# Gather index preparation shared between GpSimd and VectorE, and score-matmul placement in the last table tile

A Trainium2 kernel in raw Bass, reviewed for correctness before it was run.

## The reference

~~~python
import numpy as np
import jax
import jax.numpy as jnp
def _softmax(x, axis=-1):
    return jax.nn.softmax(x, axis=axis)
def _gelu(x):
    return jax.nn.gelu(x, approximate=True)
def _silu(x):
    return jax.nn.silu(x)
def _sigmoid(x):
    return jax.nn.sigmoid(x)
def _layernorm(x, axis=-1, eps=1e-05):
    m = jnp.mean(x, axis=axis, keepdims=True)
    v = jnp.var(x, axis=axis, keepdims=True)
    return (x - m) / jnp.sqrt(v + eps)
def _scatter_add(tgt, idx, src, axis=0):
    return tgt.at[idx].add(src)
def _segment_sum(src, seg, n):
    return jax.ops.segment_sum(src, seg, n)
kernel_name = 'mk_gnn_resnorm_d1_gnn_r32_f15448'
def setup_inputs(seed: int=0):
    np.random.seed(seed)
    _w = jnp.asarray
    def _rec_inputs():
        import jax
        import jax.numpy as jnp
        _gk = jax.random.key(seed)
        x = -0.0001126 + 1 * jax.random.normal(jax.random.fold_in(_gk, 1), (3125, 256), jnp.float32)
        src = jax.random.randint(jax.random.fold_in(_gk, 2), (50000,), 0, 3125, jnp.int32)
        dst = jax.random.randint(jax.random.fold_in(_gk, 3), (50000,), 0, 3125, jnp.int32)
        _o = jnp.argsort(dst, stable=True)
        src = src[_o]
        dst = dst[_o]
        edge_type_8 = jax.random.randint(jax.random.fold_in(_gk, 12), (50000,), 0, 8, jnp.int32)
        return (x, src, dst, edge_type_8)
    x, src, dst, edge_type_8 = _rec_inputs()
    def _L0_gnn_setup():
        import jax, jax.numpy as jnp
        import numpy as np
        N, E, R, H, D = (30000, 9375, 8, 8, 32)
        IN_F = 256
        NEG_SLOPE = 0.2
        key = jax.random.key(seed)
        k = jax.random.split(key, 6)
        x = jax.random.normal(k[0], (N, IN_F), dtype=jnp.float32)
        W = jax.random.normal(k[1], (R, H * D, IN_F), dtype=jnp.float32) * 0.05
        attn_src = jax.random.normal(k[2], (H, D), dtype=jnp.float32) * 0.1
        attn_dst = jax.random.normal(k[3], (H, D), dtype=jnp.float32) * 0.1
        edge_index = jax.random.randint(k[4], (2, E), 0, N, dtype=jnp.int64) if jax.config.read('jax_enable_x64') else jax.random.randint(k[4], (2, E), 0, N, dtype=jnp.int32)
        edge_type = jax.random.randint(k[5], (E,), 0, R, dtype=edge_index.dtype)
        return dict(x=x, W=W, attn_src=attn_src, attn_dst=attn_dst, edge_index=edge_index, edge_type=edge_type)
    _L0_gnn_all = _L0_gnn_setup()
    _L0_gnn_in = {k: v for k, v in _L0_gnn_all.items() if k in ('W', 'attn_src', 'attn_dst')}
    del _L0_gnn_all
    return {'x': x, 'src': src, 'dst': dst, 'edge_type_8': edge_type_8, 'L0_gnn_W': _L0_gnn_in['W'], 'L0_gnn_attn_src': _L0_gnn_in['attn_src'], 'L0_gnn_attn_dst': _L0_gnn_in['attn_dst']}
def reference(x, src, dst, edge_type_8, L0_gnn_W, L0_gnn_attn_src, L0_gnn_attn_dst):
    import jax
    import jax.numpy as jnp
    def _L0_gnn_ref(x, W, attn_src, attn_dst, edge_index, edge_type):
        import jax, jax.numpy as jnp
        import numpy as np
        N, E, R, H, D = (30000, 9375, 8, 8, 32)
        IN_F = 256
        NEG_SLOPE = 0.2
        n = x.shape[0]
        r = W.shape[0]
        h, d = attn_src.shape
        h_all = jnp.einsum('nf,rof->rno', x, W).reshape(r, n, h, d)
        src, dst = (edge_index[0], edge_index[1])
        h_src = h_all[edge_type, src]
        h_dst = h_all[edge_type, dst]
        scores = jnp.einsum('ehd,hd->eh', h_src, attn_src) + jnp.einsum('ehd,hd->eh', h_dst, attn_dst)
        scores = jnp.where(scores > 0, scores, NEG_SLOPE * scores)
        amax = jnp.maximum(jax.ops.segment_max(scores, dst, num_segments=n), 0.0)
        w = jnp.exp(scores - amax[dst])
        denom = jax.ops.segment_sum(w, dst, num_segments=n) + 1e-12
        w = w / denom[dst]
        msg = h_src * w[..., None]
        out = jax.ops.segment_sum(msg, dst, num_segments=n)
        return out.reshape(n, h * d)
    edge_index = jnp.stack([src, dst])
    x = _layernorm(x + _L0_gnn_ref(x, L0_gnn_W, L0_gnn_attn_src, L0_gnn_attn_dst, edge_index, edge_type_8), axis=-1)
    return x
_drawn_inputs = setup_inputs
def setup_inputs(seed=0):
    import zlib
    import numpy as np
    out = dict(_drawn_inputs(seed))
    spreads = {}
    factors = {}
    for name, (base, spread) in spreads.items():
        noise = np.random.default_rng([zlib.crc32(name.encode()), seed]).standard_normal(out[name].shape)
        drawn = base * np.exp(spread * noise) if base else spread * noise
        out[name] = jnp.asarray(drawn.astype(out[name].dtype))
    for name, factor in factors.items():
        out[name] = (out[name] * factor).astype(out[name].dtype)
    return out
~~~

## The kernel before

This version passed the check below.

Parts that the change does not touch are left out, as marked.

~~~python
import numpy as np
N, F = 3125, 256
R, H, D = 8, 8, 32
E = 50000
NEG_SLOPE = 0.2
DENOM_EPS = 1e-12
LN_EPS = 1e-5
P = 128
KT = F // P
WINDOWS = -(-N // P)
TAIL = N - (WINDOWS - 1) * P
EP = 125
T = 4
GE = EP * T
GROUPS = E // GE
STEPS = GROUPS - 1 + WINDOWS
Q = 4
QUADS = STEPS // Q
SLOTS = 3
ROW = F + H
HD = D + 1
GROW = ROW + H
C = 4
PRE = 5
PAD = 32
BIG = 1e30
SPRAY = EP // 16 * 16
TAIL_SPRAY = TAIL // 16 * 16
PARTS = [(0, 5), (5, 5), (10, 5), (15, 5), (20, 4), (24, 1)]
EARLY = 4
MAGIC = 0x5F3759DF
NEWTON = 3
assert GROUPS * GE == E and QUADS * Q == STEPS and PRE * WINDOWS == STEPS + 1
assert (QUADS - 1) % SLOTS == 0 and WINDOWS % (2 * C) == 1
def gnn_kernel(nc, x, src, dst, etype, W, attn_src, attn_dst, out):
# ... lines 36 to 38 left out
    ALU = mybir.AluOpType
    ACT = mybir.ActivationFunctionType
# ... lines 41 to 45 left out
    AXX = mybir.AxisListType.X
    ds = bass.ds
    with ExitStack() as ctx:
        def sb(name, shape, dt=F32, c=ctx):
            return c.enter_context(nc.sbuf_tensor(name, shape, dt))
        def ps(name):
            return ctx.enter_context(nc.psum_tensor(name, [P, 512], F32))
        def sem(name):
            return ctx.enter_context(nc.semaphore(name))
        def dram(name, shape, dt=F32):
            return nc.dram_tensor(name, shape, dt, kind="Internal").ap()
# ... lines 57 to 84 left out
        WT = [sb(f"WT{l}", [P, KT, R * F], F32R, build) for l in "hl"]
        A = [sb(f"A{l}", [P, KT, 2 * H * R], F32R, build) for l in "hl"]
# ... lines 87 to 126 left out
        G = sb("G", [EP, SLOTS, Q * T, GROW])
# ... lines 128 to 136 left out
        M = sb("M", [P, 2, H])
# ... lines 138 to 196 left out
        TABS = 4
        SWEEPS = (WINDOWS - 1) // 2
        CHUNKS = (WINDOWS - 1) // C
        @block.sync
        def _(sp):
# ... lines 202 to 218 left out
            for k in range(Q):
                ks = slice(k * QUADS, (k + 1) * QUADS)
                for ps_ in (slice(0, SPRAY), slice(SPRAY, EP)):
                    sp.dma_start(rec[ps_, ks, :, :].rearrange("p s t c -> p s (t c)"),
                                 recs_d[ks, ps_].rearrange("s p c -> p s c")).then_inc(rec_in, 16)
            sp.wait_ge(tabs, TABS)
            for b, n in ((0, CHUNKS // 2 + 1), (1, CHUNKS // 2)):
                sp.wait_ge(chunk_st[b], 32 * n)
            def stage_scores(s, j, cond):
                w = sp.value_load(wtab[0:1, ds(s, 1)], min_val=0, max_val=WINDOWS - 1)
                if cond is not None:
                    sp.wait_ge(sd_mm, cond)
                sp.dma_start(sdw[:, j, :, :].rearrange("p a c -> p (a c)"),
                             sdst_d[ds(w, 1), :, :].rearrange("a p c -> p (a c)")).then_inc(sdw_in[j], 16)
            for j in range(PRE):
                stage_scores(j, j, None)
            with sp.Fori(1, WINDOWS - 1) as i:
                for j in range(PRE):
                    stage_scores(i * PRE + j, j, i * PRE + j + 1 - PRE)
            for j in range(PRE - 1):
                s = (WINDOWS - 1) * PRE + j
                stage_scores(s, j, s + 1 - PRE)
            sp.wait_ge(brks_out, 16)
            def breaks(q, b):
                for g_ in range(Q):
                    sp.dma_start(brk[g_ * PAD:g_ * PAD + H, b, :, :].rearrange("p a e -> p (a e)"),
                                 brks_d[ds(q * Q + g_, 1), :].to_broadcast([H, 2 * GE])).then_inc(brk_in[b], 16)
            def keep_acc(s, b):
                w = sp.value_load(wtab[0:1, ds(s, 1)], min_val=0, max_val=WINDOWS - 1)
                sp.wait_ge(acc_made, s + 3)
                sp.wait_ge(acc_st, s * 16 + 32)
                sp.dma_start(accW[:, ds(w, 1), :, :].rearrange("p a h d -> p (a h d)"), accS[:, b, :]).then_inc(acc_st, 16)
            sp.wait_ge(zeroed, 3)
            sp.wait_ge(acc_made, 2)
# ... lines 253 to 271 left out
            for c, (w0, n) in enumerate(PARTS):
                sp.wait_ge((o_act, o_pool, o_dve)[c // 2], w0 + n - PARTS[c // 2 * 2][0])
                if w0 + n < WINDOWS:
                    sp.dma_start(out[w0 * P:(w0 + n) * P, :].rearrange("(w p) f -> p w f", p=P), xres[:, w0:w0 + n, :]).then_inc(o_st, 16)
                else:
                    for lo, hi in ((0, TAIL_SPRAY), (TAIL_SPRAY, TAIL)):
                        sp.dma_start(out[w0 * P + lo:w0 * P + hi, :], xres[lo:hi, w0, :]).then_inc(o_st, 16)
            sp.wait_ge(o_st, 16 * (len(PARTS) + 1))
        @block.gpsimd
        def _(pool):
            nc.gpsimd.memset(ident[:, :], 0.0).then_inc(consts0, 1)
            nc.gpsimd.memset(headsel[:, :, :], 1.0).then_inc(consts0, 1)
            nc.gpsimd.iota(iota_row[:, :], pattern=[[1, P]], base=0, channel_multiplier=0).then_inc(consts, 1)
            nc.gpsimd.iota(iota_col[:, :], pattern=[[1, 1]], base=0, channel_multiplier=1).then_inc(consts, 1)
            nc.gpsimd.memset(ones[:, :], 1.0).then_inc(consts, 1)
            pool.wait_ge(consts0, 2)
            nc.gpsimd.affine_select(out=ident[:, :], in_=ident[:, :], compare_op=ALU.not_equal, fill=1.0,
                                    base=0, pattern=[[-1, P]], channel_multiplier=1).then_inc(consts, 1)
            nc.gpsimd.affine_select(out=headsel[:, :, :], in_=headsel[:, :, :], compare_op=ALU.is_ge, fill=0.0,
                                    base=0, pattern=[[P, 2], [-D, H]], channel_multiplier=1).then_inc(consts0, 1)
            pool.wait_ge(consts0, 3)
            nc.gpsimd.affine_select(out=headsel[:, :, :], in_=headsel[:, :, :], compare_op=ALU.is_ge, fill=0.0,
                                    base=D - 1, pattern=[[-P, 2], [D, H]], channel_multiplier=-1).then_inc(consts, 1)
            pool.wait_ge(flag_steps, 5)
            pool.wait_ge(edges_in, 64)
            flag = pool.value_load(unsorted[0:1, 0:1], min_val=0, max_val=GROUPS)
            with pool.If(flag):
# ... lines 299 to 302 left out
                bring(dst)
                nc.gpsimd.memset(before[:, :, :], 1.0).then_inc(before_made, 1)
                pool.wait_ge(before_made, 1)
                nc.gpsimd.affine_select(out=before[:, :, :], in_=before[:, :, :], compare_op=ALU.is_gt, fill=0.0,
                                        base=0, pattern=[[1, T], [-1, GE]], channel_multiplier=T).then_inc(before_made, 1)
                with pool.Fori(0, GROUPS) as i:
                    pool.wait_ge(row_used, i + 1)
                    pool.dma_start(rowb[:, :], dst.rearrange("(g e) -> g e", g=GROUPS)[ds(i, 1), :].to_broadcast([EP, GE])).then_inc(row_in, 16)
                for n, a in ((1, src), (2, etype)):
                    pool.wait_ge(column_used, n)
                    bring(a)
                pool.wait_ge(column_used, 4)
                with pool.Fori(0, GROUPS * T) as i:
                    nc.gpsimd.tensor_copy(place[:, :], places[:, ds(i, 1)]).then_inc(record_made, 1)
                    nc.gpsimd.tensor_copy(record[:, :], srt[:, ds(i, 1), :].rearrange("p a c -> p (a c)")).then_inc(record_made, 1)
                    pool.wait_ge(record_made, i * 2 + 2)
                    pool.nop(nofuse=True)
                    nc.gpsimd.indirect_dma_start(sorted_d, bass.IndirectOffsetOnAxis(ap=place[:, 0:1], axis=0), record[:, :], None).then_inc(sort_out, 16)
                    pool.wait_ge(sort_out, i * 16 + 16)
                    pool.nop(nofuse=True)
                back_rows = recS[0:GROUPS, 0:3 * GE]
                pool.dma_start(back_rows, sorted_d.rearrange("(g e) c -> g (e c)", g=GROUPS)).then_inc(sort_in, 16)
                pool.wait_ge(sort_in, 16 * 13)
                for m, a in enumerate((srcE, dstE, typE)):
                    nc.gpsimd.tensor_copy(a[:, :], back_rows.rearrange("g (e c) -> g e c", c=3)[:, :, m]).then_inc(back, 1)
                pool.wait_ge(back, 3)
            pool.nop(nofuse=True).then_inc(edges_ok, 1)
            pool.wait_ge(rec_out, 48)
            pool.wait_ge(gcol_made, 1)
            pool.nop(nofuse=True)
            for rows, table_d in ((dstS, dstrow_d), (recS, rec_d.rearrange("g p c -> g (p c)")), (brkS, brk_d)):
                nc.gpsimd.indirect_dma_start(rows[:, :], None, table_d,
                                             bass.IndirectOffsetOnAxis(ap=gcol[:, 0:1], axis=0)).then_inc(steps_in, 16)
            def stage(s, j, cond):
                if cond is not None:
                    pool.wait_ge(oht, cond)
                pool.dma_start(drow[:, j, :], dstrows_d[ds(s, 1), :].to_broadcast([P, GE])).then_inc(drow_in[j], 16)
            pool.wait_ge(dsts_out, 16)
            for j in range(PRE):
                stage(j, j, None)
            with pool.Fori(1, WINDOWS - 1) as i:
                for j in range(PRE):
                    stage(i * PRE + j, j, i * PRE + j + 1 - PRE)
            for j in range(PRE - 1):
                s = (WINDOWS - 1) * PRE + j
                stage(s, j, s + 1 - PRE)
            pool.wait_ge(rec_in, 32 * Q)
            for b, n in ((0, SWEEPS + 2), (1, SWEEPS)):
                pool.wait_ge(h_st[b], 16 * n)
            pool.wait_ge(sd_done, STEPS)
            def gather(q, z, cond, n=None):
                if n is not None:
                    for g in range(Q):
                        pool.wait_ge(gath[z][g], n)
                nc.gpsimd.tensor_copy(idx[:, z, :].rearrange("p (g t) -> p g t", g=Q),
                                      rec[:, ds(q * Q, Q), :, 0]).then_inc(idx_made, 1)
                pool.wait_ge(idx_made, q + 1)
                pool.nop(nofuse=True)
                for g in range(Q):
                    if cond is not None:
                        pool.wait_ge(p_mm, cond + g)
                        pool.nop(nofuse=True)
                    for t in range(T):
                        nc.gpsimd.indirect_dma_start(G[:, z, g * T + t, 0:ROW], None, table,
                                                     bass.IndirectOffsetOnAxis(ap=idx[:, z, g * T + t:g * T + t + 1], axis=0)).then_inc(gath[z][g], 16)
            for z in range(SLOTS):
                gather(z, z, None)
            with pool.Fori(1, QUADS // SLOTS) as i:
                for z in range(SLOTS):
                    gather(i * SLOTS + z, z, (i * SLOTS + z - SLOTS) * Q + 1, i * 16 * T)
            gather(QUADS - 1, 0, (QUADS - 1 - SLOTS) * Q + 1, (QUADS // SLOTS) * 16 * T)
            pool.wait_ge(xres_in, 32)
            for c in range(EARLY):
                w0, n = PARTS[c]
                cs = slice(w0, w0 + n)
                pool.wait_ge(rd_made, 2 * c + 2)
                a = accW[:, cs, :, 0:D].rearrange("p w h d -> p (w h) d")
                nc.gpsimd.tensor_tensor(a, a, rden[:, cs, :].rearrange("p w h -> p (w h)").unsqueeze(2).to_broadcast([P, n * H, D]),
                                        ALU.mult).then_inc(y_made, 1)
                pool.wait_ge(y_made, c + 1)
                x_ = xres[:, cs, :].rearrange("p w (h d) -> p (w h) d", h=H)
                nc.gpsimd.tensor_tensor(x_, a, x_, ALU.add).then_inc(ysum_made, 1)
            pool.wait_ge(shift_made, 1)
            for w in range(PARTS[2][0], PARTS[EARLY][0]):
                nc.gpsimd.tensor_scalar(xres[:, w, :], xres[:, w, :], rstd[:, w:w + 1], shift[:, w:w + 1], ALU.mult, ALU.add).then_inc(o_pool, 1)
        @block.tensor
        def _(pe):
            HI_LO = ((0, 0), (0, 1), (1, 0))
            pe.wait_ge(consts, 5)
            pe.wait_ge(flag_steps, 4)
            nc.tensor.matmul(psE[0][0:1, 2 * P:2 * P + 2], ones[0:GROUPS, 0:1], bad[:, :], start=True, stop=True).then_inc(bad_mm, 1)
            pe.wait_ge(w_in, 16 * R)
            pe.wait_ge(bd_made, 2)
            for r in range(R):
                if r == R // 2:
                    pe.wait_ge(cmp_made, 1)
                    nc.tensor.matmul(psE[0][:, 0:STEPS], ones[0:GROUPS, :], cmp[:, :], start=True, stop=True).then_inc(cnt_mm, 1)
                    nc.tensor.matmul(psE[0][0:STEPS, P:P + 1], cmp[:, :], ones[0:GROUPS, 0:1], start=True, stop=True).then_inc(cnt_mm, 1)
                for k in range(KT):
                    for a in range(2):
                        mm = nc.tensor.matmul(psE[1][:, (k * R + r) * 16:(k * R + r) * 16 + 16],
                                              Wnat[:, 2 * r + a, k * P:(k + 1) * P], Bd[:, a, :], start=a == 0, stop=a == 1)
            mm.then_inc(a_mm, 1)
            pe.wait_ge(a_lo, 4)
            pe.wait_ge(tabs, 1)
            pe.wait_ge(gcol_made, 1)
            def turn_W(c):
                if c >= 4:
                    pe.wait_ge(wt_lo, c - 3)
                for k in range(KT):
                    mm = nc.tensor.transpose(psH[c % 4][:, k * P:(k + 1) * P], Wnat[:, c, k * P:(k + 1) * P], ident[:, :])
                mm.then_inc(wt_mm, 1)
            def turn_x(n, b, cb, j):
                if not (isinstance(n, int) and n < 2):
                    pe.wait_ge(xt_lo, n - 1)
                for k in range(KT):
                    mm = nc.tensor.transpose(psX[b][:, k * P:(k + 1) * P], xin[:, cb, j, k * P:(k + 1) * P], ident[:, :])
                mm.then_inc(xt_mm, 1)
            def score(n, b, cb, j):
                pe.wait_ge(xt_lo, n + 1)
                if not (isinstance(n, int) and n < 2):
                    pe.wait_ge(sd_lo, n - 1)
                    pe.wait_ge(ssrc_out, n - 1)
# ... lines 426 to 429 left out
                mm.then_inc(sc_mm, 1)
            def chunk(c, cb, landed, tiles=C):
                pe.wait_ge(x_in[cb], landed)
                for j in range(tiles):
                    turn_x(c * C + j, j % 2, cb, j)
                    if isinstance(c, int) and c < 2:
                        turn_W((c * C + j) * 2)
                        turn_W((c * C + j) * 2 + 1)
                    if j:
                        score(c * C + j - 1, (j - 1) % 2, cb, j - 1)
                score(c * C + tiles - 1, (tiles - 1) % 2, cb, tiles - 1)
            chunk(0, 0, 16)
            chunk(1, 1, 16)
            with pe.Fori(1, CHUNKS // 2) as i:
                for cb in range(2):
                    chunk(i * 2 + cb, cb, i * 16 + 16)
            chunk(CHUNKS, 0, 16 * (CHUNKS // 2 + 1), 1)
            def sd_step(s, j, b, c, n):
                pe.wait_ge(sdw_in[j], n)
                pe.wait_ge(oht, s + 1)
                if c is not None:
                    pe.wait_ge(sdm_made, c)
                for t in range(T):
                    for m in range(3):
                        mm = nc.tensor.matmul(psE[b][0:EP, t * 64:t * 64 + 64],
                                              ohT[:, b, :].rearrange("p (e t) -> p t e", t=T)[:, t, :],
                                              sdw[:, j, m, :], start=m == 0, stop=m == 2)
                mm.then_inc(sd_mm, 1)
            def table_tile(i, b, landed, steps, hcond, first):
                pe.wait_ge(xT_in[b], landed)
                done = 0
                for c in range(4):
                    if hcond is not None:
                        pe.wait_ge(h_out, hcond + c)
                    for k in range(KT):
                        for m, (xp, wp) in enumerate(HI_LO):
                            mm = nc.tensor.matmul(psH[c][:, :], xT[:, b, xp, k, :], WT[wp][:, k, c * 512:c * 512 + 512],
                                                  start=k + m == 0, stop=k == KT - 1 and m == 2)
                    mm.then_inc(h_mm, 1)
                    for j in range(c, c + 1 + c // 3):
                        if j < steps:
                            sd_step(i * PRE + j, j, (b + j) % 2, None if first and j < 2 else i * PRE + j - 1, i * 16 + 16)
            pe.wait_ge(wt_lo, 2 * R)
            pe.wait_ge(ssrc_out, WINDOWS)
            pe.wait_ge(sd_lo, WINDOWS)
            table_tile(0, 0, 16, PRE, None, True)
            table_tile(1, 1, 16, PRE, 1, False)
            with pe.Fori(1, SWEEPS) as i:
                for b in range(2):
                    table_tile(i * 2 + b, b, i * 16 + 16, PRE, (i * 2 + b - 1) * 4 + 1, False)
            n = WINDOWS - 1
            table_tile(n, 0, 16 * (SWEEPS + 1), PRE - 1, (n - 1) * 4 + 1, False)
            def sums(q, g, z):
                s = q * Q + g
                pe.wait_ge(oh_made, s + 1)
                pe.wait_ge(msg_made, s + 1)
                pe.wait_ge(first_made, q + 1)
                if not (isinstance(q, int) and q == 0):
                    pe.wait_ge(scaled, s - 3)
                for t in range(T):
                    mm = nc.tensor.matmul(psP[g][:, 0:GROW], onehot[:, g % 2, t, :], G[:, z, g * T + t, :],
                                          start=t == 0, stop=t == T - 1)
                mm.then_inc(p_mm, 1)
            def turn_scores(q):
                pe.wait_ge(s4_made, q + 1)
                if not (isinstance(q, int) and q == 0):
                    pe.wait_ge(sT_out, q)
                for t in range(T):
                    mm = nc.tensor.transpose(psT[:, t * P:t * P + EP], s4[:, t, :, :].rearrange("p g h -> p (g h)"), ident[0:EP, 0:EP])
                mm.then_inc(sT_mm, 1)
            def turn_max(q):
                pe.wait_ge(mT_made, q + 1)
                if not (isinstance(q, int) and q == 0):
                    pe.wait_ge(first_made, q)
                for t in range(T):
                    mm = nc.tensor.transpose(psM[0:EP, t * P:(t + 1) * P], mT[:, :].rearrange("p (e t) -> p t e", t=T)[:, t, :], ident[:, :])
                mm.then_inc(m_mm, 1)
            def quad(q, z):
                sums(q - 1, 0, z)
# ... lines 509 to 515 left out
            turn_max(0)
            for q in range(1, SLOTS + 1):
                quad(q, q - 1)
            with pe.Fori(1, (QUADS - 1) // SLOTS) as i:
                for z in range(SLOTS):
                    quad(i * SLOTS + z + 1, z)
            for g in range(Q):
                sums(QUADS - 1, g, (QUADS - 1) % SLOTS)
        @block.scalar
        def _(act):
            def load_chunk(c, cb):
                act.dma_start(xin[:, cb, :, :], x[ds(c * C * P, C * P), :].rearrange("(j p) f -> p j f", p=P)).then_inc(x_in[cb], 16)
            for a, v in enumerate((attn_src, attn_dst)):
                act.dma_start(attn_col[:, a, :], v.rearrange("h d -> (h d)").rearrange("(a o) -> o a", a=2), allow_slow_non_contiguous=True).then_inc(attn_in, 16)
# ... lines 530 to 542 left out
            def keep_scores(n, b, cb, j):
                act.wait_ge(sc_mm, n + 1)
                nc.scalar.copy(sdo[:, cb, j, 0, :], psE[b][:, 320:384]).then_inc(sd_hi, 1)
                nc.scalar.copy(ssrc[:, ds(n, 1), :].rearrange("p a c -> p (a c)"), psE[b][:, 256:320]).then_inc(ssrc_out, 1)
            def store_chunk(c, cb, tiles=C):
                if tiles == C:
                    act.wait_ge(xt_lo, c * C + C)
                    act.dma_start(xT_d[ds(c * C, C), :, :].rearrange("j p c -> p j c"),
                                  xTs[:, cb, :, :, :].rearrange("p j a c -> p j (a c)").bitcast(F32)).then_inc(chunk_st[cb], 16)
                    act.wait_ge(sd_parts, (c * C + C) * 2)
                    act.dma_start(sdst_d[ds(c * C, C), :, :].rearrange("j p c -> p j c"),
                                  sdo[:, cb, :, :, :].rearrange("p j a c -> p j (a c)")).then_inc(chunk_st[cb], 16)
                else:
                    act.wait_ge(xt_lo, WINDOWS)
                    act.dma_start(xT_d[WINDOWS - 1], xTs[:, cb, 0, :, :].rearrange("p a c -> p (a c)").bitcast(F32)).then_inc(chunk_st[cb], 16)
                    act.wait_ge(sd_parts, 2 * WINDOWS)
                    act.dma_start(sdst_d[WINDOWS - 1], sdo[:, cb, 0, :, :].rearrange("p a c -> p (a c)")).then_inc(chunk_st[cb], 16)
            def keep_chunk(c, cb, stored, load, tiles=C):
                if stored is not None:
                    act.wait_ge(chunk_st[cb], stored)
                for j in range(tiles):
                    keep_xT(c * C + j, j % 2, cb, j)
                    if isinstance(c, int) and c < 2:
                        keep_W((c * C + j) * 2)
                        keep_W((c * C + j) * 2 + 1)
                    if j:
                        keep_scores(c * C + j - 1, (j - 1) % 2, cb, j - 1)
                if load is not None:
                    load()
                keep_scores(c * C + tiles - 1, (tiles - 1) % 2, cb, tiles - 1)
# ... lines 573 to 582 left out
            def load_xT(n, b):
                act.dma_start(xT[:, b, :, :, :].rearrange("p a k n -> p (a k n)").bitcast(F32), xT_d[ds(n, 1), :, :].rearrange("a p c -> p (a c)")).then_inc(xT_in[b], 16)
            def keep_tile(i, b, stored, load, rows=P):
                if stored is not None:
                    act.wait_ge(h_st[b], stored)
                nc.scalar.copy(hbuf[:, b, :, :, D], ssrc[:, ds(i, 1), :].rearrange("p a (r h) -> p (a r) h", r=R)).then_inc(hs_out, 1)
                for c in range(4):
                    act.wait_ge(h_mm, i * 4 + c + 1)
                    nc.scalar.copy(hbuf[:, b, 2 * c:2 * c + 2, :, 0:D].rearrange("p r h d -> p (r h) d"),
                                   psH[c][:, :].rearrange("p (r d) -> p r d", d=D)).then_inc(h_out, 1)
                if load is not None:
                    load_xT(i + 2, b)
                act.wait_ge(h_out, i * 4 + 4)
                act.wait_ge(hs_out, i + 1)
                for lo, hi in ((0, rows),) if rows == P else ((0, TAIL_SPRAY), (TAIL_SPRAY, TAIL)):
                    act.dma_start(table[ds(i * P * R + lo * R, (hi - lo) * R), :].rearrange("(p r) c -> p (r c)", r=R),
                                  hbuf[lo:hi, b, :, :, :].rearrange("p r h d -> p (r h d)")).then_inc(h_st[b], 16)
            for b, n in ((0, CHUNKS // 2 + 1), (1, CHUNKS // 2)):
# ... lines 601 to 661 left out
        def _(dve):
# ... lines 663 to 680 left out
            with dve.If(flag):
# ... lines 682 to 695 left out
                with dve.Fori(0, GROUPS) as i:
                    dve.wait_ge(row_in, i * 16 + 16)
                    row = rowb[:, :].unsqueeze(1).to_broadcast([EP, T, GE])
                    c = ds(i * T, T)
                    v.tensor_copy(thr[:, c], own[:, c]).then_inc(thr_made, 1)
                    v.tensor_tensor(less[:, :, :], row, own[:, c].unsqueeze(2).to_broadcast([EP, T, GE]), ALU.is_equal).then_inc(thr_made, 1)
# ... lines 702 to 704 left out
                    with dve.Fori(0, GROUPS) as j:
                        k = ds(j * T, T)
                        v.tensor_tensor(less[:, :, :], row, thr[:, k].unsqueeze(2).to_broadcast([EP, T, GE]), ALU.is_lt).then_inc(less_made, 1)
                        count(k, i * (GROUPS + 1) + j + 2)
# ... lines 709 to 757 left out
            def low_scores(n, b, cb, j):
                dve.wait_ge(ssrc_out, n + 1)
                if not (isinstance(n, int) and n < 2):
                    dve.wait_ge(sd_parts, (n - 1) * 2)
                v.tensor_tensor(sdr[:, b, :], psE[b][:, 320:384], sdo[:, cb, j, 0, :], ALU.subtract).then_inc(sd_lo, 1)
# ... lines 763 to 766 left out
            def low_chunk(c, cb, stored, tiles=C):
                if stored is not None:
                    dve.wait_ge(chunk_st[cb], stored)
                for j in range(tiles):
                    low_xT(c * C + j, j % 2, cb, j)
                    if isinstance(c, int) and c < 2:
                        low_W((c * C + j) * 2)
                        low_W((c * C + j) * 2 + 1)
# ... lines 775 to 782 left out
            low_chunk(CHUNKS, 0, 32 * (CHUNKS // 2), 1)
            def oht_step(s, j, b, n, cond):
                dve.wait_ge(drow_in[j], n)
                if cond is not None:
                    dve.wait_ge(sd_mm, cond)
                v.tensor_scalar(ohT[:, b, :], drow[:, j, :], node[:, ds(s, 1)], None, ALU.is_equal).then_inc(oht, 1)
                v.tensor_tensor(rmask[:, b, :, :], rec[:, ds(s, 1), :, 2:3].rearrange("p a t c -> p (a t) c").to_broadcast([EP, T, R]),
                                iota_row[0:EP, 0:R].unsqueeze(1).to_broadcast([EP, T, R]), ALU.is_equal).then_inc(rm_made, 1)
            def pick_step(s, b):
                dve.wait_ge(sd_mm, s + 1)
                dve.wait_ge(rm_made, s + 1)
                v.tensor_tensor(sdm[:, b, :, :].rearrange("p (t h) r -> p t h r", t=T),
                                psE[b][0:EP, 0:256].rearrange("p (t h r) -> p t h r", t=T, h=H),
                                rmask[:, b, :, :].unsqueeze(2).to_broadcast([EP, T, H, R]), ALU.mult).then_inc(sdm_made, 1)
                dve.wait_ge(sdm_made, s + 1)
                v.tensor_reduce(sdS[:, ds(s, 1), :, :].rearrange("p a t h -> p (a t h)"), sdm[:, b, :, :],
                                axis=AXX, op=ALU.add).then_inc(sd_done, 1)
            dve.wait_ge(rec_in, 32 * Q)
            oht_step(0, 0, 0, 16, None)
            oht_step(1, 1, 1, 16, None)
            pick_step(0, 0)
            with dve.Fori(0, SWEEPS) as i:
                for j in range(2 * PRE):
                    s = i * (2 * PRE) + j + 2
                    oht_step(s, (j + 2) % PRE, j % 2, (i * 2 + (j + 2) // PRE + 1) * 16, s - 1)
                    pick_step(s - 1, (j + 1) % 2)
            for s in (STEPS - 2, STEPS - 1):
                oht_step(s, s % PRE, s % 2, (s // PRE + 1) * 16, s - 1)
                pick_step(s - 1, (s - 1) % 2)
            pick_step(STEPS - 1, 1)
            dve.wait_ge(sd_done, STEPS)
            dve.wait_ge(keep_made, 2)
            for b, n in ((0, SWEEPS + 2), (1, SWEEPS)):
                dve.wait_ge(h_st[b], 16 * n)
            v.memset(brk[:, :, :, :], 0.0).then_inc(zeroed, 1)
            v.memset(accS[:, :, :], 0.0).then_inc(acc_made, 2)
            v.memset(s4[:, :, :, :], 0.0).then_inc(zeroed, 1)
            v.memset(M[:, :, :], 0.0).then_inc(mnew, 1)
            v.memset(dab[:, :, :], 0.0).then_inc(dab_made, 2)
            dve.wait_ge(mnew, 1)
            dve.wait_ge(dab_made, 2)
            dve.wait_ge(acc_made, 2)
            v.memset(xres[:, WINDOWS - 1, :], 0.0).then_inc(zeroed, 1)
            dve.wait_ge(zeroed, 3)
            def scores(q, z, n):
                for g in range(Q):
                    dve.wait_ge(gath[z][g], n)
                gs = G[:, z, :, 0:ROW].rearrange("p (g t) (h d) -> p g t h d", g=Q, h=H)
                for g in range(Q):
                    i_ = v.tensor_tensor(sraw[:, :, :].rearrange("p (t g) h -> p g t h", g=Q)[:, g, :, :], gs[:, g, :, :, D],
                                         sdS[:, ds(q * Q + g, 1), :, :].rearrange("p a t h -> p (a t) h"), ALU.add)
                i_.then_inc(sraw_made, 1)
                dve.wait_ge(sraw_made, q + 1)
                v.scalar_tensor_tensor(out=s4[:, :, :, 0:H].rearrange("p t g h -> p (t g) h"), in0=sraw[:, :, :],
                                       scalar=NEG_SLOPE, in1=sraw[:, :, :], op0=ALU.mult, op1=ALU.max).then_inc(s4_made, 1)
            def scans(q, b, n):
                dve.wait_ge(sT_out, q + 1)
                dve.wait_ge(brk_in[b], n)
                v.tensor_tensor_scan(fwd[:, :], brk[:, b, 0, :], sT[:, :], -BIG, ALU.add, ALU.max).then_inc(fwd_made, 1)
                dve.wait_ge(fwd_made, q + 1)
                if not (isinstance(q, int) and q == 0):
                    dve.wait_ge(m_mm, q)
                v.tensor_tensor_scan(mT[:, ::-1], brk[:, b, 1, ::-1], fwd[:, ::-1], -BIG, ALU.add, ALU.max).then_inc(mT_made, 1)
            def shifted(q, z):
                dve.wait_ge(m_mm, q + 1)
                pm = psM[0:EP, :].rearrange("p (c h) -> p c h", h=PAD)[:, :, 0:H]
                if not (isinstance(q, int) and q == 0):
                    dve.wait_ge(w_made, q)
                v.tensor_tensor(dif[:, :, :], s4[:, :, :, 0:H].rearrange("p t g h -> p (t g) h"), pm, ALU.subtract).then_inc(dif_made, 1)
                v.tensor_tensor(G[:, z, :, ROW:GROW].rearrange("p (g t) h -> p g t h", g=Q),
                                pm.rearrange("p (t g) h -> p g t h", g=Q),
                                rec[:, ds(q * Q, Q), :, 3:4].to_broadcast([EP, Q, T, H]), ALU.mult).then_inc(first_made, 1)
            def messages(q, z, g):
                s = q * Q + g
                v.scalar_tensor_tensor(out=onehot[:, g % 2, :, :],
                                       in0=rec[:, ds(s, 1), :, 1:2].rearrange("p a t c -> p (a t) c").to_broadcast([EP, T, P]),
                                       scalar=win128[0:EP, ds(s, 1)],
                                       in1=iota_row[0:EP, :].unsqueeze(1).to_broadcast([EP, T, P]),
                                       op0=ALU.subtract, op1=ALU.is_equal).then_inc(oh_made, 1)
                dve.wait_ge(w_made, q + 1)
                f = G[:, z, g * T:(g + 1) * T, 0:ROW].rearrange("p t (h d) -> p t h d", h=H)
                v.tensor_tensor(f[:, :, :, 0:D], f[:, :, :, 0:D], f[:, :, :, D:HD].to_broadcast([EP, T, H, D]), ALU.mult).then_inc(msg_made, 1)
            def maxima(q, g):
                s = q * Q + g
                b, o_ = g % 2, (g + 1) % 2
                dve.wait_ge(p_mm, s + 1)
                dve.wait_ge(mnew, s + 1)
                dve.wait_ge(dab_made, s * 2 + 2)
                k = keep[:, ds(s, 1)]
                ms = psP[g][:, ROW:GROW]
                v.scalar_tensor_tensor(out=M[:, b, :], in0=M[:, o_, :], scalar=k, in1=ms, op0=ALU.mult, op1=ALU.max).then_inc(mnew, 1)
# ... lines 874 to 876 left out
            def merge(q, g):
# ... lines 878 to 882 left out
                v.scalar_tensor_tensor(out=accS[:, b, :].rearrange("p (h d) -> p h d", h=H),
                                       in0=accS[:, (g + 1) % 2, :].rearrange("p (h d) -> p h d", h=H), scalar=keep[:, ds(s, 1)],
                                       in1=eab[:, b, 0:H].unsqueeze(2).to_broadcast([P, H, HD]), op0=ALU.mult, op1=ALU.mult).then_inc(acc_scaled, 1)
                dve.wait_ge(acc_scaled, s + 1)
# ... lines 887 to 890 left out
            def quad(q, c, gathered, broken, before=True):
                zq, zp = (c + 1) % SLOTS, c % SLOTS
                messages(q - 1, zp, 0)
                if before:
# ... lines 895 to 908 left out
                merge(q - 1, 1)
            for q in range(1, 2 * SLOTS + 1):
                quad(q, q - 1, (q // SLOTS + 1) * 16 * T, (q // 2 + 1) * 16 * Q, q > 1)
            with dve.Fori(1, (QUADS - 1) // (2 * SLOTS) - 1) as i:
                for c in range(2 * SLOTS):
                    quad(i * (2 * SLOTS) + c + 1, c, (i * 2 + (c + 1) // SLOTS + 1) * 16 * T, (i * SLOTS + (c + 1) // 2 + 1) * 16 * Q)
            def inverse(c, den=None):
                w0, n = PARTS[c]
                cs = slice(w0, w0 + n)
                if den is None:
                    dve.wait_ge(acc_st, 16 * (GROUPS - 1 + w0 + n + 2))
                    den = accW[:, cs, :, D]
# ... lines 921 to 958 left out
            inverted = {QUADS - 4: 0, QUADS - 2: 1, QUADS - 1: 2}
            for q in range(QUADS - 2 * SLOTS, QUADS):
                quad(q, q - 1, (q // SLOTS + 1) * 16 * T, (q // 2 + 1) * 16 * Q)
                if q in inverted:
# ... lines 963 to 997 left out
def kernel(x, src, dst, edge_type_8, L0_gnn_W, L0_gnn_attn_src, L0_gnn_attn_dst):
# ... lines 999 to 1005 left out
    for name, a in named.items():
        a = np.ascontiguousarray(a)
        arrays[f"in_{name}"] = a
        aps[name] = nc.dram_tensor(f"in_{name}", a.shape, mybir.dt.from_np(a.dtype), kind="ExternalInput").ap()
    out = nc.dram_tensor("out_0", (N, F), mybir.dt.float32, kind="ExternalOutput").ap()
# ... lines 1011 to 1014 left out
~~~

## The change

The edge loop gathers table rows through indices held in three slots of `idx`. GpSimd used to wait for a slot's earlier gathers and then make the slot's next indices itself. VectorE already waits for those gathers in `scores`, so it now writes the indices for quad `q + SLOTS` there, and GpSimd makes only the first three sets and goes straight to issuing descriptors. In the short last table tile, the four destination-score steps are issued after all the table matmuls, so the final table rows leave earlier.

~~~diff
--- before.py
+++ after.py
@@ -349,14 +349,12 @@
             pool.wait_ge(rec_in, 32 * Q)
             for b, n in ((0, SWEEPS + 2), (1, SWEEPS)):
                 pool.wait_ge(h_st[b], 16 * n)
             pool.wait_ge(sd_done, STEPS)
-            def gather(q, z, cond, n=None):
-                if n is not None:
-                    for g in range(Q):
-                        pool.wait_ge(gath[z][g], n)
-                nc.gpsimd.tensor_copy(idx[:, z, :].rearrange("p (g t) -> p g t", g=Q),
-                                      rec[:, ds(q * Q, Q), :, 0]).then_inc(idx_made, 1)
+            def gather(q, z, cond):
+                if cond is None:
+                    nc.gpsimd.tensor_copy(idx[:, z, :].rearrange("p (g t) -> p g t", g=Q),
+                                          rec[:, ds(q * Q, Q), :, 0]).then_inc(idx_made, 1)
                 pool.wait_ge(idx_made, q + 1)
                 pool.nop(nofuse=True)
                 for g in range(Q):
                     if cond is not None:
@@ -368,10 +366,10 @@
             for z in range(SLOTS):
                 gather(z, z, None)
             with pool.Fori(1, QUADS // SLOTS) as i:
                 for z in range(SLOTS):
-                    gather(i * SLOTS + z, z, (i * SLOTS + z - SLOTS) * Q + 1, i * 16 * T)
-            gather(QUADS - 1, 0, (QUADS - 1 - SLOTS) * Q + 1, (QUADS // SLOTS) * 16 * T)
+                    gather(i * SLOTS + z, z, (i * SLOTS + z - SLOTS) * Q + 1)
+            gather(QUADS - 1, 0, (QUADS - 1 - SLOTS) * Q + 1)
             pool.wait_ge(xres_in, 32)
             for c in range(EARLY):
                 w0, n = PARTS[c]
                 cs = slice(w0, w0 + n)
@@ -465,9 +463,9 @@
                         for m, (xp, wp) in enumerate(HI_LO):
                             mm = nc.tensor.matmul(psH[c][:, :], xT[:, b, xp, k, :], WT[wp][:, k, c * 512:c * 512 + 512],
                                                   start=k + m == 0, stop=k == KT - 1 and m == 2)
                     mm.then_inc(h_mm, 1)
-                    for j in range(c, c + 1 + c // 3):
+                    for j in range(c, c + 1 + c // 3) if steps == PRE else range(steps if c == 3 else 0):
                         if j < steps:
                             sd_step(i * PRE + j, j, (b + j) % 2, None if first and j < 2 else i * PRE + j - 1, i * 16 + 16)
             pe.wait_ge(wt_lo, 2 * R)
             pe.wait_ge(ssrc_out, WINDOWS)
@@ -826,8 +824,10 @@
             dve.wait_ge(zeroed, 3)
             def scores(q, z, n):
                 for g in range(Q):
                     dve.wait_ge(gath[z][g], n)
+                if not isinstance(q, int) or q + SLOTS < QUADS:
+                    v.tensor_copy(idx[:, z, :].rearrange("p (g t) -> p g t", g=Q), rec[:, ds((q + SLOTS) * Q, Q), :, 0]).then_inc(idx_made, 1)
                 gs = G[:, z, :, 0:ROW].rearrange("p (g t) (h d) -> p g t h d", g=Q, h=H)
                 for g in range(Q):
                     i_ = v.tensor_tensor(sraw[:, :, :].rearrange("p (t g) h -> p g t h", g=Q)[:, g, :, :], gs[:, g, :, :, D],
                                          sdS[:, ds(q * Q + g, 1), :, :].rearrange("p a t h -> p (a t) h"), ALU.add)
~~~

## The check

The check is the build for the chip, then a run in the instruction-level simulator with its race detector on. The run must end, and the outputs must be finite and agree with the reference within bounds. The ways it can end:

A. it passes
B. a data race: two accesses to the same memory (SBUF, PSUM or DRAM) that nothing orders, a PSUM bank conflict among them
C. a semaphore race: a wait that different increments can meet, or an increment or clear that is not ordered with a wait and can change what the wait sees
D. deadlock or hang: instructions wait on each other for ever, whether the build finds the cycle, the simulator stops, or the run times out
E. NaN or inf turns up in an output or on the way
F. wrong values: finite, but they differ from the reference by more than the check allows
G. a read of memory that was never written or still holds another tile's data, or an access out of bounds
H. the build refuses the kernel: no space, an operand or instruction that the hardware rules do not allow, or a check of the builder such as low-precision accumulation
I. the chip stops the program with an error

## The review, before the run

**Sizes.** WINDOWS is 25, STEPS 124, QUADS 31, SLOTS 3, Q and T 4. Each quad issues 16 indirect DMAs and adds 64 to each of its four `gath[z][g]`.

**Increment totals on `idx_made`.** GpSimd adds three, for q = 0 to 2. VectorE adds one in each `scores(q)` with `q + SLOTS < QUADS`, so 28 for q = 0 to 27. The total of 31 matches the last `pool.wait_ge(idx_made, q + 1)`. Totals alone do not show which increment meets which wait.

**Reuse of `idx[:, z, :]`.** VectorE overwrites slot z after `dve.wait_ge(gath[z][g], n)` for all four g. The DMAs that read the old indices have then landed. Safe.

**Reuse of `G` and `gath`.** GpSimd no longer waits on `gath`. The VectorE increment it waits for follows VectorE's wait on the same semaphores, and `p_mm >= cond + g` still guards the rows. Safe for q >= 3, provided `idx_made` means what it should.

**`idx_made` during the first three quads (least trust).** The increments now come from two engines, and nothing orders VectorE's first one after GpSimd's second and third. VectorE's `scores(0)` needs only `gath[0][*] >= 64`. GpSimd does not wait for those DMAs to land before it continues with `gather(1, 1, None)` and `gather(2, 2, None)`.

A likely order:
1. GpSimd copies slot 0 (value 1), passes wait 1 and issues 16 DMAs.
2. GpSimd copies slot 1 (value 2), passes wait 2 and starts issuing 16 more DMAs.
3. Quad 0 lands. VectorE is already parked in `scores(0)`, writes the quad 3 indices into slot 0 and raises the value to 3.
4. GpSimd issues the slot 2 copy and reaches `wait_ge(idx_made, 3)`, which is already met.

The slot 2 DMAs may then read `idx[:, 2, :]` while their copy is still in flight. The Trainium skill's DMA page puts SWDGE first-byte latency near 1 µs and the fixed cost of a DMA near 2 µs. Sixteen issues for quad 1 give step 3 ample time.

Even with other timing, wait 2 or wait 3 can be met by either engine's increment. `pool.nop(nofuse=True)` supplies no completion order. The old code was sound because GpSimd alone incremented `idx_made`. A separate semaphore for VectorE's index sets would remove the ambiguity. A semaphore check should object at the increment or the wait, before any data-race report on slot 2.

**Deadlock.** `scores(q)` needs `gath` of quad q, which needs indices from `scores(q - 3)`. The chain runs backwards to the three GpSimd copies, with no cycle.

**Last table tile.** The conditional iterable parses. With `steps` = 4 it runs j = 0 to 3 once, at c = 3. The `h_mm` increments do not depend on the score steps, and `oht`, `sdm_made` and `sdw_in` keep their values and order. `psH` and `psE` stay apart. Safe.

**Bounds and dtype.** The highest `rec` slice starts at (27 + 3) * 4 = 120 and covers four of 124 steps. In the dynamic loop q runs from 7 to 24, so skipping the `QUADS` test is right. Source and destination are both `[EP, Q, T]`. The values are below 25,000, exact in fp32, so moving the copy between engines keeps them.

**Initialisation.** VectorE has already waited for `rec_in` at `32 * Q`, and `h_st` and `sd_done` before the edge loop. No unwritten read is added.

Chances: A 11%, B 10%, C 71%, D 2%, E 1%, F 2%, G 1%, H 1%, I 1%.

Forecast: C.

## The result

The version failed with a semaphore race.

~~~text
SemaphoreRace: DVE (I-4470) increments semaphore 178:idx_made from 3 to 4 and is not ordered after Pool (I-1120)'s wait for it >= 2, which can be met by Pool (I-1118) (incremented it to 2) and also by this update: on hardware the wait may pass after either.
~~~

## The repair

A later version passed the same check. Against the failing version:

~~~diff
--- before.py
+++ after.py
@@ -345,30 +345,31 @@
                     stage(i * PRE + j, j, i * PRE + j + 1 - PRE)
             for j in range(PRE - 1):
                 s = (WINDOWS - 1) * PRE + j
                 stage(s, j, s + 1 - PRE)
             pool.wait_ge(rec_in, 32 * Q)
             for b, n in ((0, SWEEPS + 2), (1, SWEEPS)):
                 pool.wait_ge(h_st[b], 16 * n)
             pool.wait_ge(sd_done, STEPS)
             def gather(q, z, cond):
-                if cond is None:
-                    nc.gpsimd.tensor_copy(idx[:, z, :].rearrange("p (g t) -> p g t", g=Q),
-                                          rec[:, ds(q * Q, Q), :, 0]).then_inc(idx_made, 1)
-                pool.wait_ge(idx_made, q + 1)
+                if cond is not None:
+                    pool.wait_ge(idx_made, q + 1)
                 pool.nop(nofuse=True)
                 for g in range(Q):
                     if cond is not None:
                         pool.wait_ge(p_mm, cond + g)
                         pool.nop(nofuse=True)
                     for t in range(T):
                         nc.gpsimd.indirect_dma_start(G[:, z, g * T + t, 0:ROW], None, table,
                                                      bass.IndirectOffsetOnAxis(ap=idx[:, z, g * T + t:g * T + t + 1], axis=0)).then_inc(gath[z][g], 16)
+            for z in range(SLOTS):
+                nc.gpsimd.tensor_copy(idx[:, z, :].rearrange("p (g t) -> p g t", g=Q), rec[:, z * Q:(z + 1) * Q, :, 0]).then_inc(idx_made, 1)
+            pool.wait_ge(idx_made, SLOTS)
             for z in range(SLOTS):
                 gather(z, z, None)
             with pool.Fori(1, QUADS // SLOTS) as i:
                 for z in range(SLOTS):
                     gather(i * SLOTS + z, z, (i * SLOTS + z - SLOTS) * Q + 1)
             gather(QUADS - 1, 0, (QUADS - 1 - SLOTS) * Q + 1)
             pool.wait_ge(xres_in, 32)
             for c in range(EARLY):
                 w0, n = PARTS[c]
~~~

## Which parts matter

Each of these was run through the same check:

- only the part of the repair at lines 354 to 357 (from `if cond is None:`) of the failing version: read memory that it had not written, or went out of bounds ("RuntimeError: Attempt to read data for sbuf tensor idx (id: 67) accessed memory that's potentially conflicting with /   - dstE (line 50, ")
- only the part of the repair at lines 366 to 366 (from `for z in range(SLOTS):`) of the failing version: failed with a data race ("RaceCondition: Single-core race (core 0) / READ(idx) without proper synchronization with prior op WRITE(idx) which is Pool instruction #144, but this READ is only synchronized with Pool instructions through #143. / Prior Instruction I-1071 :  PL TensorCopy wait:S[idx_made]>=3 out=[dt.int32@idx_set:[[48, 125], [1, 16]]] in=[dt.int32@rec_set:[[1984, 125], [4, 16]]]  update:S[idx_made]++1")

## Why

**The fault.** After the change, two engines increment `idx_made`. GpSimd increments it with its copy inside `gather`, under `if cond is None:`. VectorE increments it with the new `v.tensor_copy(idx[:, z, :]...` in `scores`. GpSimd still uses one running count, `pool.wait_ge(idx_made, q + 1)`. That count identifies a set of indices only if the increments arrive in one fixed order.

**What is ordered.** VectorE's first increment is in `scores(0)`, behind `dve.wait_ge(gath[z][g], n)` for slot 0. Those counts come from the DMAs of `gather(0, 0, None)`, which GpSimd issues after its wait for `idx_made >= 1`. So the increment comes after that wait.

GpSimd does not wait for those DMAs to land. It goes on to the slot 1 copy and the wait for 2, then the slot 2 copy and the wait for 3. Nothing puts VectorE's first increment after either of these waits.

**How the message arises.** The tool names the wait for `>= 2` and a VectorE update "from 3 to 4".
- The update must be the one in `scores(0)`. The one in `scores(1)` needs the slot 1 DMAs, which come after the wait for 2.
- It found the value 3 because all three GpSimd copies had already counted, so in this run the wait was met properly.
- The checker objects to another legal order. With the count at 1 and the slot 1 copy unfinished, VectorE's update makes it 2 and the wait passes. The slot 1 DMAs may then read `idx` before its copy lands.

By the same reasoning the wait for 3 is exposed too. The message does not name it.

**The repair.** It makes all three copies first, then `pool.wait_ge(idx_made, SLOTS)`, and only then issues the first gather. VectorE's first increment depends on a gather landing, so it must now follow the wait for 3, and only GpSimd's three copies can meet that wait. From the fourth count on, all increments come from VectorE alone, in its program order, and `gather` waits for `q + 1` only when `cond is not None`. This cures the ordering and does not merely silence the check.

**Both parts are needed, as the partial runs show.**
- Lines 354 to 357 alone remove the copies from `gather` and put none in their place. The first DMAs read an `idx` that was never filled. The tool reports a read of `idx` that conflicts with `dstE`.
- Line 366 alone adds the early copies but keeps those in `gather`. After three increments the wait for 1 is already met, so the repeated slot 0 copy is not waited for. The tool reports a READ of `idx` against a `TensorCopy` carrying `wait:S[idx_made]>=3`. That is the first copy after the new wait, the one in `gather(0, 0, None)`.

**What has nothing to do with it.** The new order of `sd_step` in the last table tile stays in the passing version. Writing `rec[:, z * Q:(z + 1) * Q, :, 0]` instead of the `ds` form names the same slice for the first three quads. The removal of GpSimd's waits on `gath` also stays.

**Not settled.** No run shows a stale index being used. A separate semaphore for VectorE's copies would also separate the two sources of increments; not run.

## On a chip

Whether it could do harm is not settled: if VectorE's increment came before a GpSimd copy finished, and nothing else on the chip held the DMAs back, they could take leftover bytes as row indices. This rests on the code and on the Trainium skill's GPSIMD page, which says that a Q7 core does not wait for the other cores to finish the previous Pool instruction, so that a Pool instruction reading partitions another core wrote can read stale bytes. Whether chip timing ever reaches that order is not shown; in the simulated run all three copies had counted first.

## The review in hindsight

The forecast was right, and the deciding step was "nothing orders VectorE's first one after GpSimd's second and third". It followed from noticing that the increments now come from two engines and that GpSimd goes on without waiting for quad 0 to land. The conclusion that "wait 2 or wait 3 can be met by either engine's increment" is the tool's objection, and the wait for 2 is the one it names.

The order the review illustrates is a legal one; what it did not support is calling it likely. The review says "VectorE is already parked in `scores(0)`" and has the count raised to 3, calling that order likely. In the run the update went from 3 to 4, after all three GpSimd copies. The code shows VectorE doing several memsets and `dve.wait_ge(zeroed, 3)` between the waits on `h_st` and `scores(0)`, so its being parked there was assumed and not checked. The verdict did not depend on it.

The review suggested a separate semaphore. The repair that passed keeps one semaphore and places a single wait before the first gather.

## What to carry to other kernels

When a change lets a second engine increment a semaphore that another engine waits on by running count, check each wait for whether every new increment that is not meant to count towards it is ordered after it, or after all the increments that are meant to count. Matching totals do not show this. For a warm-up, check that all increments of the first engine are made and their sum waited for before the work that releases the second engine starts, and that the first engine does not increment the semaphore again later. When early copies replace copies made later, check that the early copies and their wait are added and that the old copies are taken out: in the runs here, each half alone failed in its own way.
